# Layer norm inside the place-and-relate pass split between the Vector and Scalar engines, with the square reduction and the normalised result taken over by ScalarE

A Trainium2 kernel in raw Bass, reviewed for correctness before it was run.

## The reference

~~~python
import numpy as np
import jax
import jax.numpy as jnp
def _softmax(x, axis=-1):
    return jax.nn.softmax(x, axis=axis)
def _gelu(x):
    return jax.nn.gelu(x, approximate=True)
def _silu(x):
    return jax.nn.silu(x)
def _sigmoid(x):
    return jax.nn.sigmoid(x)
def _layernorm(x, axis=-1, eps=1e-05):
    m = jnp.mean(x, axis=axis, keepdims=True)
    v = jnp.var(x, axis=axis, keepdims=True)
    return (x - m) / jnp.sqrt(v + eps)
def _scatter_add(tgt, idx, src, axis=0):
    return tgt.at[idx].add(src)
def _segment_sum(src, seg, n):
    return jax.ops.segment_sum(src, seg, n)
kernel_name = 'mk_gnn_resnorm_d4_gnn_r32_1c2ccd'
def setup_inputs(seed: int=0):
    np.random.seed(seed)
    _w = jnp.asarray
    def _rec_inputs():
        import jax
        import jax.numpy as jnp
        _gk = jax.random.key(seed)
        x = -0.000202 + 1 * jax.random.normal(jax.random.fold_in(_gk, 1), (50000, 64), jnp.float32)
        src = jax.random.randint(jax.random.fold_in(_gk, 2), (50000,), 0, 50000, jnp.int32)
        dst = jnp.minimum((50000 * jax.random.uniform(jax.random.fold_in(_gk, 3), (50000,)) ** 2.0).astype(jnp.int32), 49999)
        _o = jnp.argsort(dst, stable=True)
        src = src[_o]
        dst = dst[_o]
        edge_type_8 = jax.random.randint(jax.random.fold_in(_gk, 13), (50000,), 0, 8, jnp.int32)
        edge_weight1 = jax.random.uniform(jax.random.fold_in(_gk, 14), (50000, 1), jnp.float32, 0.0, 0.999999)
        return (x, src, dst, edge_type_8, edge_weight1)
    x, src, dst, edge_type_8, edge_weight1 = _rec_inputs()
    def _L0_gnn_setup():
        import jax, jax.numpy as jnp
        import numpy as np
        N_NODES = 3125
        N_EDGES = 50000
        D_FEAT = 64
        key = jax.random.key(seed)
        k1, k2 = jax.random.split(key)
        x = jax.random.normal(k1, (N_NODES, D_FEAT), dtype=jnp.float32)
        edge_index = jax.random.randint(k2, (2, N_EDGES), 0, N_NODES, dtype=jnp.int64)
        return {'x': x, 'edge_index': edge_index}
    _L0_gnn_all = _L0_gnn_setup()
    _L0_gnn_in = {k: v for k, v in _L0_gnn_all.items() if k in ()}
    del _L0_gnn_all
    def _L1_gnn_setup():
        import jax, jax.numpy as jnp
        import numpy as np
        N_NODE = 50000
        N_EDGE = 31250
        IN_CH = 64
        HID_CH = 64
        NUM_REL = 8
        key = jax.random.key(seed)
        k1, k2, k3, k4 = jax.random.split(key, 4)
        x = jax.random.normal(k1, (N_NODE, IN_CH), dtype=jnp.float32)
        W = jax.random.normal(k2, (NUM_REL, IN_CH, HID_CH), dtype=jnp.float32)
        edge_index = jax.random.randint(k3, (2, N_EDGE), 0, N_NODE, dtype=jnp.int64)
        rel = jax.random.randint(k4, (N_EDGE,), 0, NUM_REL, dtype=jnp.int64)
        return {'x': x, 'W': W, 'edge_index': edge_index, 'rel': rel, 'num_node': N_NODE, 'num_edge': N_EDGE}
    _L1_gnn_all = _L1_gnn_setup()
    _L1_gnn_in = {k: v for k, v in _L1_gnn_all.items() if k in ('W',)}
    del _L1_gnn_all
    def _L2_gnn_setup():
        import jax, jax.numpy as jnp
        import numpy as np
        N_NODES = 50000
        N_EDGES = 25000
        NODE_NF = 64
        HIDDEN_NF = 128
        def _linear_params(key, fan_in, fan_out):
            kw, kb = jax.random.split(key)
            bound = 1.0 / np.sqrt(fan_in)
            W = jax.random.uniform(kw, (fan_in, fan_out), minval=-bound, maxval=bound, dtype=jnp.float32)
            b = jax.random.uniform(kb, (fan_out,), minval=-bound, maxval=bound, dtype=jnp.float32)
            return (W, b)
        key = jax.random.key(seed)
        ks = jax.random.split(key, 8)
        h = jax.random.normal(ks[0], (N_NODES, NODE_NF), dtype=jnp.float32)
        row = jax.random.randint(ks[1], (N_EDGES,), 0, N_NODES)
        col = jax.random.randint(ks[2], (N_EDGES,), 0, N_NODES)
        dist = jax.random.uniform(ks[3], (N_EDGES, 1), dtype=jnp.float32)
        eW1, eb1 = _linear_params(ks[4], 2 * NODE_NF + 1, HIDDEN_NF)
        eW2, eb2 = _linear_params(ks[5], HIDDEN_NF, HIDDEN_NF)
        nW1, nb1 = _linear_params(ks[6], HIDDEN_NF + NODE_NF, HIDDEN_NF)
        nW2, nb2 = _linear_params(ks[7], HIDDEN_NF, NODE_NF)
        return {'h': h, 'row': row, 'col': col, 'dist': dist, 'eW1': eW1, 'eb1': eb1, 'eW2': eW2, 'eb2': eb2, 'nW1': nW1, 'nb1': nb1, 'nW2': nW2, 'nb2': nb2}
    _L2_gnn_all = _L2_gnn_setup()
    _L2_gnn_in = {k: v for k, v in _L2_gnn_all.items() if k in ('eW1', 'eb1', 'eW2', 'eb2', 'nW1', 'nb1', 'nW2', 'nb2')}
    del _L2_gnn_all
    def _L3_gnn_setup():
        import jax, jax.numpy as jnp
        import numpy as np
        N = 3125
        E = 50000
        D = 64
        def _gcn_conv(x, src, dst, W, b, n):
            h = x @ W
            deg = jax.ops.segment_sum(jnp.ones(src.shape, x.dtype), dst, num_segments=n)
            dinv = jnp.where(deg > 0, jax.lax.rsqrt(deg), 0.0)
            norm = dinv[src] * dinv[dst]
            msg = h[src] * norm[:, None]
            return jax.ops.segment_sum(msg, dst, num_segments=n) + b
        key = jax.random.key(seed)
        ks = jax.random.split(key, 8)
        s = 1.0 / np.sqrt(D)
        return {'x': jax.random.normal(ks[0], (N, D), dtype=jnp.float32), 'edge_index': jax.random.randint(ks[1], (2, E), 0, N, dtype=jnp.int32), 'W1': jax.random.normal(ks[2], (D, D), dtype=jnp.float32) * s, 'b1': jnp.zeros((D,), dtype=jnp.float32), 'W2': jax.random.normal(ks[3], (D, D), dtype=jnp.float32) * s, 'b2': jnp.zeros((D,), dtype=jnp.float32), 'W_emb': jax.random.normal(ks[4], (D, D), dtype=jnp.float32) * s, 'b_emb': jnp.zeros((D,), dtype=jnp.float32)}
    _L3_gnn_all = _L3_gnn_setup()
    _L3_gnn_in = {k: v for k, v in _L3_gnn_all.items() if k in ('W1', 'b1', 'W2', 'b2', 'W_emb', 'b_emb')}
    del _L3_gnn_all
    return {'x': x, 'src': src, 'dst': dst, 'edge_type_8': edge_type_8, 'edge_weight1': edge_weight1, 'L1_gnn_W': _L1_gnn_in['W'], 'L2_gnn_eW1': _L2_gnn_in['eW1'], 'L2_gnn_eb1': _L2_gnn_in['eb1'], 'L2_gnn_eW2': _L2_gnn_in['eW2'], 'L2_gnn_eb2': _L2_gnn_in['eb2'], 'L2_gnn_nW1': _L2_gnn_in['nW1'], 'L2_gnn_nb1': _L2_gnn_in['nb1'], 'L2_gnn_nW2': _L2_gnn_in['nW2'], 'L2_gnn_nb2': _L2_gnn_in['nb2'], 'L3_gnn_W1': _L3_gnn_in['W1'], 'L3_gnn_b1': _L3_gnn_in['b1'], 'L3_gnn_W2': _L3_gnn_in['W2'], 'L3_gnn_b2': _L3_gnn_in['b2'], 'L3_gnn_W_emb': _L3_gnn_in['W_emb'], 'L3_gnn_b_emb': _L3_gnn_in['b_emb']}
def reference(x, src, dst, edge_type_8, edge_weight1, L1_gnn_W, L2_gnn_eW1, L2_gnn_eb1, L2_gnn_eW2, L2_gnn_eb2, L2_gnn_nW1, L2_gnn_nb1, L2_gnn_nW2, L2_gnn_nb2, L3_gnn_W1, L3_gnn_b1, L3_gnn_W2, L3_gnn_b2, L3_gnn_W_emb, L3_gnn_b_emb):
    import jax
    import jax.numpy as jnp
    def _L0_gnn_ref(x, edge_index):
        import jax, jax.numpy as jnp
        import numpy as np
        N_NODES = 3125
        N_EDGES = 50000
        D_FEAT = 64
        row, col = (edge_index[0], edge_index[1])
        n = x.shape[0]
        deg = jax.ops.segment_sum(jnp.ones(row.shape[0], dtype=x.dtype), row, num_segments=n)
        deg_inv_sqrt = jnp.where(deg > 0, jax.lax.rsqrt(jnp.maximum(deg, 1.0)) * jnp.where(deg > 0, 1.0, 0.0), 0.0)
        deg_inv_sqrt = jnp.where(deg > 0, jax.lax.rsqrt(jnp.maximum(deg, 1.0)), 0.0)
        norm = deg_inv_sqrt[row] * deg_inv_sqrt[col]
        msgs = x[col] * norm[:, None]
        out = jax.ops.segment_sum(msgs, row, num_segments=n)
        return out
    def _L1_gnn_ref(x, W, edge_index, rel, num_node, num_edge):
        import jax, jax.numpy as jnp
        import numpy as np
        N_NODE = 50000
        N_EDGE = 31250
        IN_CH = 64
        HID_CH = 64
        NUM_REL = 8
        src = edge_index[0, :num_edge]
        dst = edge_index[1, :num_edge]
        r = rel[:num_edge]
        xw = jnp.einsum('ni,rih->rnh', x, W)
        transformed = xw[r, src]
        out = jax.ops.segment_sum(transformed, dst, num_segments=num_node)
        return out
    def _L2_gnn_ref(h, row, col, dist, eW1, eb1, eW2, eb2, nW1, nb1, nW2, nb2):
        import jax, jax.numpy as jnp
        import numpy as np
        N_NODES = 50000
        N_EDGES = 25000
        NODE_NF = 64
        HIDDEN_NF = 128
        def _linear_params(key, fan_in, fan_out):
            kw, kb = jax.random.split(key)
            bound = 1.0 / np.sqrt(fan_in)
            W = jax.random.uniform(kw, (fan_in, fan_out), minval=-bound, maxval=bound, dtype=jnp.float32)
            b = jax.random.uniform(kb, (fan_out,), minval=-bound, maxval=bound, dtype=jnp.float32)
            return (W, b)
        edge_in = jnp.concatenate([h[row], h[col], dist], axis=1)
        e = jax.nn.silu(edge_in @ eW1 + eb1)
        e = jax.nn.silu(e @ eW2 + eb2)
        agg = jax.ops.segment_sum(e, row, num_segments=h.shape[0])
        node_in = jnp.concatenate([h, agg], axis=1)
        out = jax.nn.silu(node_in @ nW1 + nb1) @ nW2 + nb2
        return out
    def _L3_gnn_ref(x, edge_index, W1, b1, W2, b2, W_emb, b_emb):
        import jax, jax.numpy as jnp
        import numpy as np
        N = 3125
        E = 50000
        D = 64
        def _gcn_conv(x, src, dst, W, b, n):
            h = x @ W
            deg = jax.ops.segment_sum(jnp.ones(src.shape, x.dtype), dst, num_segments=n)
            dinv = jnp.where(deg > 0, jax.lax.rsqrt(deg), 0.0)
            norm = dinv[src] * dinv[dst]
            msg = h[src] * norm[:, None]
            return jax.ops.segment_sum(msg, dst, num_segments=n) + b
        n = x.shape[0]
        loop = jnp.arange(n, dtype=edge_index.dtype)
        src = jnp.concatenate([edge_index[0], loop])
        dst = jnp.concatenate([edge_index[1], loop])
        h = jax.nn.relu(_gcn_conv(x, src, dst, W1, b1, n))
        out = _gcn_conv(h, src, dst, W2, b2, n)
        return out + (x @ W_emb + b_emb)
    edge_index = jnp.stack([src, dst])
    x = _layernorm(x + _L0_gnn_ref(x, edge_index), axis=-1)
    x = _layernorm(x + _L1_gnn_ref(x, L1_gnn_W, edge_index, edge_type_8, 50000, 50000), axis=-1)
    x = _layernorm(x + _L2_gnn_ref(x, src, dst, edge_weight1, L2_gnn_eW1, L2_gnn_eb1, L2_gnn_eW2, L2_gnn_eb2, L2_gnn_nW1, L2_gnn_nb1, L2_gnn_nW2, L2_gnn_nb2), axis=-1)
    x = _layernorm(x + _L3_gnn_ref(x, edge_index, L3_gnn_W1, L3_gnn_b1, L3_gnn_W2, L3_gnn_b2, L3_gnn_W_emb, L3_gnn_b_emb), axis=-1)
    return x
_drawn_inputs = setup_inputs
def setup_inputs(seed=0):
    import zlib
    import numpy as np
    out = dict(_drawn_inputs(seed))
    spreads = {'L3_gnn_b1': (0.0, 0.1), 'L3_gnn_b2': (0.0, 0.1), 'L3_gnn_b_emb': (0.0, 0.1)}
    factors = {'edge_weight1': 8.0,
     'L2_gnn_eW1': 3.441,
     'L2_gnn_eb1': 8.0,
     'L2_gnn_eW2': 3.321,
     'L2_gnn_eb2': 8.0,
     'L2_gnn_nb1': 4.553}
    for name, (base, spread) in spreads.items():
        noise = np.random.default_rng([zlib.crc32(name.encode()), seed]).standard_normal(out[name].shape)
        drawn = base * np.exp(spread * noise) if base else spread * noise
        out[name] = jnp.asarray(drawn.astype(out[name].dtype))
    for name, factor in factors.items():
        out[name] = (out[name] * factor).astype(out[name].dtype)
    return out
~~~

## The kernel before

This version passed the check below.

Parts that the change does not touch are left out, as marked.

~~~python
import itertools
import numpy as np
import concourse.bass as bass
from concourse import mybir
from contextlib import ExitStack
F32 = mybir.dt.float32
F16 = mybir.dt.float16
BF16 = mybir.dt.bfloat16
I32 = mybir.dt.int32
U16 = mybir.dt.uint16
ALU = mybir.AluOpType
ACT = mybir.ActivationFunctionType
AX = mybir.AxisListType
P = 128
N = 50000
D = 64
HID = 128
REL = 8
QUAD = 4
QUADS = 98
ROUNDS = QUADS // 2
QE = QUAD * P
FULLQ = N // QE
RESTQ = N - FULLQ * QE
T = QUADS * QUAD
NR = P * T
PADKEY = NR - 1
NA = NR + P
CH = 28
CHUNKS = T // CH
CROUNDS = CHUNKS // 2
CW = CH * D
LASTP = P - 1
LASTT = N - LASTP * T
EPS = 1e-5
XPARTS = 8
XC = T // XPARTS
XW = XC * D
PIECE = NA * D // P // 32
HOTS = 2
GS = 16
GROUPS = 49
STEPS = GS * GROUPS
BL = 8
BH = 49
BANKS = 49
RING = 4
SLOTS = 8
UNIT = 28
PARTS = 7
PARTT = T // PARTS
PART = T // QUAD
UQ = UNIT // QUAD
HELD = 128
BATCHES = T // SLOTS
def bc(ap, shape):
    return ap.to_broadcast(shape)
def flip128(nc, out, a, ident):
# ... lines 59 to 79 left out
def edge_pass(nc, label, K, sources, key, sums, width, kind, zero=(), weights=None, degrees=False):
    ng = len(sources)
    nt = len(sums)
    with ExitStack() as ctx:
        def sb(name, shape, dt=F32):
            return ctx.enter_context(nc.sbuf_tensor(f"{label}_{name}", shape, dt))
        def ps(name, shape):
            return ctx.enter_context(nc.psum_tensor(f"{label}_{name}", shape, F32))
# ... lines 88 to 157 left out
        def _(sp):
            def clear_piece(i):
                for table in zero:
                    flat = table.rearrange("(p t) f -> p (t f)", p=P)
                    piece = flat.shape[1] // (ROUNDS - 1)
                    sp.dma_start(flat[:, bass.ds(i * piece, piece)], K["zero"][:, 0:piece]).then_inc(s_zero, 16)
            def load_weights(q, h, part):
                sp.dma_start(ew[h][0:1, 0:part],
                             weights["ew"][bass.ds(q * QE, part)].rearrange("(a n) -> a n", a=1)
# ... lines 167 to 183 left out
        def _(pool):
# ... lines 185 to 205 left out
            def body(i, first, last):
                for h in range(2):
# ... lines 208 to 212 left out
                    if not last:
# ... lines 214 to 216 left out
                        elif kind == "mlp":
                            pool.wait_ge(s_pt, q + 1)
                        else:
                            pool.wait_ge(s_sum, q + 1)
# ... lines 221 to 322 left out
        def _(pe):
# ... lines 324 to 330 left out
            def body(i, first, last):
                for h in range(2):
# ... lines 333 to 339 left out
                    if kind == "mlp":
                        if not (first and h == 0):
                            pe.wait_ge(s_ht, q)
                        for j in range(QUAD):
                            last_mm = flip128(nc, p_t[:, j * P:(j + 1) * P], rows[h][:, j, :],
                                                          K["ident"][:, :])
                        last_mm.then_inc(s_pt, 1)
                        pe.wait_ge(s_ht, q + 1)
                        pe.wait_ge(s_ew[h], 16 * (i + 1))
# ... lines 349 to 399 left out
        def _(act):
# ... lines 401 to 405 left out
            def body(i, first, last):
                for h in range(2):
# ... lines 408 to 414 left out
                    if kind == "mlp":
                        act.wait_ge(s_pt, q + 1)
                        if not (first and h == 0):
                            act.wait_ge(s_p1, q)
# ... lines 419 to 422 left out
                        nc.scalar.activation(e1[:, :], p_1[:, :], ACT.Silu,
                                             bias=weights["b1"][:, 0:1]).then_inc(s_e1, 1)
                        act.wait_ge(s_b2, q + 1)
                        if not (first and h == 0):
# ... lines 427 to 436 left out
def prepare(nc, K, src, dst, rel, x, xp):
    with ExitStack() as ctx:
        def sb(name, shape, dt=F32):
            return ctx.enter_context(nc.sbuf_tensor(f"pre_{name}", shape, dt))
# ... lines 441 to 455 left out
        p_t = [ctx.enter_context(nc.psum_tensor(f"pre_p_t{k}", [P, QUAD, P], F32)) for k in range(3)]
# ... lines 457 to 503 left out
        def _(dve):
# ... lines 505 to 529 left out
            for n, name in enumerate(("src", "dst", "rel")):
                dve.wait_ge(s_pt, n + 1)
                nc.vector.tensor_copy(K[name][:, :, :], p_t[n][:, :, 0:QUADS]).then_inc(s_v, 1)
                v += 1
                if n < 2:
# ... lines 535 to 550 left out
                    nc.vector.tensor_tensor(high[:, :, :], high[:, :, :], below[:, :, :],
                                            ALU.subtract).then_inc(s_v, 1)
                    nc.vector.scalar_tensor_tensor(out=low[:, :, :], in0=below[:, :, :],
                                                   scalar=float(T), in1=low[:, :, :],
# ... lines 555 to 582 left out
        def _(pe):
            pe.wait_ge(s_const, 10)
            for n in range(3):
                pe.wait_ge(s_rawf, n + 1)
                for j in range(QUAD):
                    mm = flip128(nc, p_t[n][:, j, 0:QUADS], rawf[n][:, j * P:(j + 1) * P],
                                             K["ident"][0:QUADS, 0:QUADS])
                mm.then_inc(s_pt, 1)
        @block.scalar
        def _(act):
# ... lines 593 to 599 left out
class Sorter:
# ... lines 601 to 702 left out
    def dve_prefix(self, dve):
        nc, K = self.nc, self.K
        dve.wait_ge(self.sem("counts"), PARTS)
        self.step(dve, nc.vector.tensor_reduce(self.total[:, :], self.counts.rearrange("p t l -> p l t"),
                                               AX.X, ALU.add))
        nc.vector.tensor_reduce(self.row[:, :], self.total[:, :], AX.X, ALU.add).then_inc(self.sem("row"), 1)
    def pe_base(self, pe):
        pe.wait_ge(self.sem("row"), 1)
# ... lines 711 to 826 left out
    def dve_unit(self, dve, u):
# ... lines 828 to 830 left out
        m = 8 * u
        dve.wait_ge(self.sem("rank"), UQ * (u + 1))
        dve.wait_ge(self.sem("found"), UQ * (u + 1))
        nc.vector.tensor_tensor(self.found[:, :, :, :],
                                self.p_v[u % len(self.p_v)][:, 0:UNIT * 2 * BL].rearrange("p (t c l) -> p t c l", c=2, l=BL),
                                bc(self.unit_low(u).unsqueeze(2), [P, UNIT, 2, BL]), ALU.mult).then_inc(s_pos, 1)
        dve.wait_ge(s_pos, m + 1)
        nc.vector.tensor_reduce(self.first[:, :, :], self.found[:, :, :, :], AX.X, ALU.add).then_inc(s_pos, 1)
        dve.wait_ge(s_pos, m + 2)
        nc.vector.scalar_tensor_tensor(out=self.pos[:, :], in0=self.first[:, :, 0], scalar=256.0,
                                       in1=self.rank[:, part], op0=ALU.mult, op1=ALU.add).then_inc(s_pos, 1)
        dve.wait_ge(s_pos, m + 3)
        nc.vector.tensor_tensor(self.posi[:, :], self.pos[:, :], self.first[:, :, 1], ALU.add).then_inc(s_pos, 1)
# ... lines 844 to 896 left out
def order_sources(nc, K, sort, x, y, zero):
    with ExitStack() as ctx:
        def sb(name, shape, dt=F32):
            return ctx.enter_context(nc.sbuf_tensor(f"s_{name}", shape, dt))
        def ps(name, shape):
            return ctx.enter_context(nc.psum_tensor(f"s_{name}", shape, F32))
        def sem(name):
            return sort.sem(name)
        HC = CH // 2
# ... lines 906 to 910 left out
        NX = 4
        LAG = 2
# ... lines 913 to 937 left out
        HCHUNKS = T // HC
# ... lines 939 to 966 left out
        def _(dve):
# ... lines 968 to 996 left out
            for q in range(QUADS):
# ... lines 998 to 1001 left out
                if q == 5:
                    dve.wait_ge(s_root, 1)
                    nc.vector.reciprocal(degree[:, :], degree[:, :]).then_inc(s_degree, 1)
                    dve.wait_ge(s_degree, 2)
                    nc.vector.tensor_tensor(K["dis"][:, :], degree[:, :], present[:, :], ALU.mult).then_inc(s_degree, 1)
# ... lines 1007 to 1056 left out
def stair_pass(nc, label, K, order, column, source, sums, fresh=None, sort=None):
    with ExitStack() as ctx:
        def sb(name, shape, dt=F32):
            return ctx.enter_context(nc.sbuf_tensor(f"{label}_{name}", shape, dt))
        def ps(name, shape):
            return ctx.enter_context(nc.psum_tensor(f"{label}_{name}", shape, F32))
# ... lines 1063 to 1136 left out
        def _(dve):
# ... lines 1138 to 1159 left out
            for g in range(GROUPS):
                if g >= 2:
                    dve.wait_ge(s_group, g - 1)
                nc.vector.tensor_tensor(hot[g % 2][:, :, :], bc(nodes[:, 0:P].unsqueeze(1), [P, GS, P]),
                                        bc(order["keys"][:, g * GS:(g + 1) * GS].unsqueeze(2), [P, GS, P]),
                                        ALU.is_equal).then_inc(s_hot, 1)
                tiles = dve.value_load(order["gates"][0:1, g, 0:1], min_val=1, max_val=T)
# ... lines 1167 to 1238 left out
            act.sem_inc(s_free, RING)
            for m in range(BANKS):
                r = m % RING
                done = act.value_load(order["banks"][0:1, m:m + 1], min_val=1, max_val=GROUPS)
                act.wait_ge(s_group, done)
                if m >= RING:
                    act.wait_ge(s_store[r], 16 * (m // RING))
                nc.scalar.copy(stage[r][:, :], ring[:, r * 512:(r + 1) * 512]).then_inc(s_stage, 1)
                act.wait_ge(s_stage, m + 1)
                nc.scalar.copy(ring[:, r * 512:(r + 1) * 512], blank[:, :]).then_inc(s_free, 1)
                act.dma_start(to[:, m * 512:(m + 1) * 512], stage[r][:, :]).then_inc(s_store[r], 16)
            for r in range(RING):
                act.wait_ge(s_store[r], 16 * ((BANKS - 1 - r) // RING + 1))
        inner.close()
        if sort is not None:
            sems += list(sort.s.values())
            sort.forget()
        clear(nc, sems)
def place_and_relate(nc, K, sort, x, agg, x1, xw, wall):
    with ExitStack() as ctx:
        def sb(name, shape, dt=F32):
            return ctx.enter_context(nc.sbuf_tensor(f"d_{name}", shape, dt))
        def ps(name, shape):
            return ctx.enter_context(nc.psum_tensor(f"d_{name}", shape, F32))
        sems = []
        def sem(name):
            sems.append(K["semaphore"](f"relate_{name}"))
            return sems[-1]
        WIDE = REL * D
        part_h = [sb(f"part_h{r}", [P, UNIT, BH], BF16) for r in range(2)]
        part_l = [sb(f"part_l{r}", [P, UNIT, BL], BF16) for r in range(2)]
        got_x = [sb(f"got_x{h}", [P, CH, D]) for h in range(2)]
        got_a = [sb(f"got_a{h}", [P, CH, D]) for h in range(2)]
        value = sb("value", [P, CH, D])
        cent = sb("cent", [P, CH, D])
        sq = sb("sq", [P, CH, D])
        result = [sb(f"result{h}", [P, CH, D]) for h in range(2)]
        mean = sb("mean", [P, CH])
        var = sb("var", [P, CH])
        std = sb("std", [P, CH])
        rstd = sb("rstd", [P, CH])
        xt = [sb(f"xt{h}", [P, 2, P]) for h in range(2)]
        stage = [sb(f"stage{r}", [P, QUAD, WIDE]) for r in range(3)]
        p_k = [ps("p_k", [P, QUAD, P])]
        p_ht = [ps("p_ht", [P, QUAD, P])]
        p_v = [ps("p_v", [P, 512])]
        p_t = ps("p_t", [P, 2, P])
        NW = 4
        p_w = [ps(f"p_w{r}", [P, WIDE]) for r in range(NW)]
        sort.digits(sb)
        sort.placing(sb, lambda t: part_h[t // UNIT % 2][:, t % UNIT, :], lambda u: part_l[u % 2][:, :, :],
                     p_k, p_ht, p_v)
        s_in = [sem(f"in{h}") for h in range(2)]
        s_out = [sem(f"out{h}") for h in range(2)]
        s_store = [sem(f"store{r}") for r in range(3)]
        s_v = sem("v")
        s_value = sem("value")
        s_w = sem("w")
        s_c = sem("c")
        s_sq = sem("sq")
        s_var = sem("var")
        s_std = sem("std")
        s_done = sem("done")
        s_pt = sem("pt")
        s_xt = sem("xt")
        s_pw = sem("pw")
        s_ed = sem("ed")
        s_ea = sem("ea")
        s_put = K["slots_dma"]
        before = K["landed"]()
        inner = ctx.enter_context(ExitStack())
        block = inner.enter_context(nc.Block())
        to = xw.rearrange("(p t r) f -> p (t r f)", p=P, r=REL)
        SLOTS_ALL = CHUNKS * UQ
        by_dve = 1
        def evacuated(eng, m):
            if m % QUAD < by_dve:
                eng.wait_ge(s_ed, m // QUAD * by_dve + m % QUAD + 1)
            else:
                eng.wait_ge(s_ea, m // QUAD * (QUAD - by_dve) + m % QUAD - by_dve + 1)
        @block.gpsimd
        def _(pool):
            for t in range(T):
                sort.pool_put(pool, t, s_put, before)
            for r in range(SLOTS):
                pool.wait_ge(s_put[r], before + 16 * (T // SLOTS))
        @block.sync
        def _(sp):
            def load(c):
                h = c % 2
                if c >= 2:
                    sp.wait_ge(s_value, c - 1)
                for got, of in ((got_x, x), (got_a, agg)):
                    sp.dma_start(got[h][:, :, :].rearrange("p t f -> p (t f)"), chunk_of(of, c)).then_inc(s_in[h], 16)
            load(0)
            load(1)
            for c in range(CHUNKS + 1):
                for n in range(UQ):
                    s = (c - 1) * UQ + n
                    if n == 2 and 1 <= c and c + 1 < CHUNKS:
                        load(c + 1)
                    if n == 0 and c >= 1:
                        sp.wait_ge(s_done, c)
                        sp.dma_start(chunk_of(x1, c - 1), result[(c - 1) % 2][:, :, :].rearrange("p t f -> p (t f)")
                                     ).then_inc(s_out[(c - 1) % 2], 16)
                    if s >= 1:
                        w = s - 1
                        sp.wait_ge(s_ed, by_dve * (w + 1))
                        sp.wait_ge(s_ea, (QUAD - by_dve) * (w + 1))
                        sp.dma_start(to[:, w * QUAD * WIDE:(w + 1) * QUAD * WIDE],
                                     stage[w % 3][:, :, :].rearrange("p t f -> p (t f)")).then_inc(s_store[w % 3], 16)
            w = SLOTS_ALL - 1
            sp.wait_ge(s_ed, by_dve * (w + 1))
            sp.wait_ge(s_ea, (QUAD - by_dve) * (w + 1))
            sp.dma_start(to[:, w * QUAD * WIDE:(w + 1) * QUAD * WIDE],
                         stage[w % 3][:, :, :].rearrange("p t f -> p (t f)")).then_inc(s_store[w % 3], 16)
            for r in range(3):
                sp.wait_ge(s_store[r], 16 * ((SLOTS_ALL - 1 - r) // 3 + 1))
            for h in range(2):
                sp.wait_ge(s_out[h], 16 * (CHUNKS // 2))
        @block.vector
        def _(dve):
            def hots(u):
                if u >= 2:
                    dve.wait_ge(sort.sem("pht"), UQ * (u - 1))
                sort.hots(u * UNIT, UNIT, part_h[u % 2][:, :, :], part_l[u % 2][:, :, :]
                          ).then_inc(sort.sem("onehot"), 1)
            def norm(c, n):
                h = c % 2
                if n == 0:
                    dve.wait_ge(s_in[h], 32 * (c // 2 + 1))
                    if c >= 1:
                        dve.wait_ge(s_c, c)
                    nc.vector.tensor_tensor(value[:, :, :], got_a[h][:, :, :],
                                            bc(K["dis"][:, c * CH:(c + 1) * CH].unsqueeze(2), [P, CH, D]), ALU.mult
                                            ).then_inc(s_v, 1)
                if n == 1:
                    dve.wait_ge(s_v, c + 1)
                    nc.vector.tensor_tensor(value[:, :, :], value[:, :, :], got_x[h][:, :, :], ALU.add
                                            ).then_inc(s_value, 1)
                if n == 2:
                    dve.wait_ge(s_value, c + 1)
                    nc.vector.tensor_reduce(mean[:, :], value[:, :, :], AX.X, ALU.add).then_inc(s_w, 1)
                    dve.wait_ge(s_w, 3 * c + 1)
                    nc.vector.tensor_scalar(mean[:, :], mean[:, :], 1.0 / D, None, ALU.mult).then_inc(s_w, 1)
                if n == 3:
                    dve.wait_ge(s_w, 3 * c + 2)
                    if c >= 1:
                        dve.wait_ge(s_done, c)
                    nc.vector.tensor_tensor(cent[:, :, :], value[:, :, :], bc(mean[:, :].unsqueeze(2), [P, CH, D]),
                                            ALU.subtract).then_inc(s_c, 1)
                if n == 5:
                    dve.wait_ge(s_sq, c + 1)
                    nc.vector.tensor_reduce(var[:, :], sq[:, :, :], AX.X, ALU.add).then_inc(s_var, 1)
                if n == 6:
                    dve.wait_ge(s_std, c + 1)
                    nc.vector.reciprocal(rstd[:, :], std[:, :]).then_inc(s_w, 1)
                    dve.wait_ge(s_w, 3 * c + 3)
                    if c >= 2:
                        dve.wait_ge(s_pt, UQ * (c - 1))
                        dve.wait_ge(s_out[h], 16 * (c // 2))
                    nc.vector.tensor_tensor(result[h][:, :, :], cent[:, :, :],
                                            bc(rstd[:, :].unsqueeze(2), [P, CH, D]), ALU.mult).then_inc(s_done, 1)
            def evacuate(w):
                if w >= 3:
                    dve.wait_ge(s_store[w % 3], 16 * (w // 3))
                for k in range(by_dve):
                    m = w * QUAD + k
                    dve.wait_ge(s_pw, m + 1)
                    nc.vector.tensor_copy(stage[w % 3][:, k, :], p_w[m % NW][:, :]).then_inc(s_ed, 1)
            sort.dve_digits(dve)
            hots(0)
            sort.dve_payload(dve)
            for c in range(CHUNKS + 1):
                for n in range(UQ):
                    s = (c - 1) * UQ + n
                    if c < CHUNKS:
                        sort.dve_rank(dve, c * UQ + n)
                    if n == 0 and c >= 1:
                        sort.dve_unit(dve, c - 1)
                    if n == 2 and c + 1 < CHUNKS:
                        hots(c + 1)
                    if c < CHUNKS:
                        norm(c, n)
                    if s >= 1:
                        evacuate(s - 1)
            evacuate(SLOTS_ALL - 1)
        @block.tensor
        def _(pe):
            def flips(s):
                c, n = s // UQ, s % UQ
                if n == 0:
                    pe.wait_ge(s_done, c + 1)
                if s >= 1:
                    pe.wait_ge(s_xt, s)
                for k in range(2):
                    t = n * QUAD + 2 * k
                    mm = flip128(nc, p_t[:, k, :], result[c % 2][:, t:t + 2, :].rearrange("p t f -> p (t f)"),
                                 K["ident"][:, :])
                mm.then_inc(s_pt, 1)
            def products(w):
                pe.wait_ge(s_xt, w + 1)
                for k in range(QUAD):
                    m = w * QUAD + k
                    if m >= NW:
                        evacuated(pe, m - NW)
                    half = (k % 2) * D
                    nc.tensor.matmul(p_w[m % NW][:, :], xt[w % 2][half:half + D, k // 2, :], wall[half:half + D, :],
                                     start=True, stop=True).then_inc(s_pw, 1)
            for c in range(CHUNKS + 1):
                for n in range(UQ):
                    q = c * UQ + n
                    s = (c - 1) * UQ + n
                    if c < CHUNKS:
                        if n == 0:
                            pe.wait_ge(sort.sem("onehot"), c + 1)
                        sort.pe_spread(pe, q)
                    if 1 <= q <= QUADS:
                        sort.pe_lookup(pe, q - 1)
                    if s >= 0:
                        flips(s)
                    if s >= 1:
                        products(s - 1)
            products(SLOTS_ALL - 1)
        @block.scalar
        def _(act):
            def evacuate(w):
                if w >= 3:
                    act.wait_ge(s_store[w % 3], 16 * (w // 3))
                for k in range(by_dve, QUAD):
                    m = w * QUAD + k
                    act.wait_ge(s_pw, m + 1)
                    nc.scalar.copy(stage[w % 3][:, k, :], p_w[m % NW][:, :]).then_inc(s_ea, 1)
            for c in range(CHUNKS + 1):
                for n in range(UQ):
                    s = (c - 1) * UQ + n
                    if c < CHUNKS:
                        sort.act_hott(act, c * UQ + n)
                    if s >= 0:
                        act.wait_ge(s_pt, s + 1)
                        if s >= 2:
                            act.wait_ge(s_pw, QUAD * (s - 1))
                        nc.scalar.copy(xt[s % 2][:, :, :], p_t[:, :, :]).then_inc(s_xt, 1)
                    if s >= 1:
                        evacuate(s - 1)
                    if c < CHUNKS and n == 4:
                        act.wait_ge(s_c, c + 1)
                        nc.scalar.activation(sq[:, :, :], cent[:, :, :], ACT.Square).then_inc(s_sq, 1)
                    if c < CHUNKS and n == 5:
                        act.wait_ge(s_var, c + 1)
                        nc.scalar.activation(std[:, :], var[:, :], ACT.Sqrt, scale=1.0 / D, bias=K["eps"][:, 0:1]
                                             ).then_inc(s_std, 1)
            evacuate(SLOTS_ALL - 1)
        inner.close()
        clear(nc, sems + list(sort.s.values()))
        sort.forget()
def node_pass(nc, label, K, kind, ins, outs, weights=None, copy=None):
    dense = kind in ("mlp", "conv1", "conv2")
    conv = kind in ("conv1", "conv2")
    normed = kind != "conv1"
    NQ = CH // QUAD
    NS = 2 * NQ
    with ExitStack() as ctx:
        def sb(name, shape, dt=F32):
            return ctx.enter_context(nc.sbuf_tensor(f"{label}_{name}", shape, dt))
        def ps(name, shape):
            return ctx.enter_context(nc.psum_tensor(f"{label}_{name}", shape, F32))
        sems = []
        def sem(name):
            sems.append(K["semaphore"](f"node_{name}"))
            return sems[-1]
        widths = [t.shape[1] for t in ins]
        late = 1 if kind == "conv2" else 0
        early = len(ins) - late
        got = [[sb(f"in{n}_{h}", [P, CH, w]) for h in range(2)] for n, w in enumerate(widths)]
        result = [[sb(f"out{n}_{h}", [P, CH, D]) for h in range(2)] for n in range(len(outs))]
        value = [sb(f"value{h}", [P, CH, D]) for h in range(2)]
        s_in = [sem(f"in{h}") for h in range(2)]
        s_late = [sem(f"late{h}") for h in range(2)]
        s_out = [sem(f"out{h}") for h in range(2)]
        s_turn = sem("turn")
        s_tail = sem("tail")
        s_done = sem("done")
        s_v = sem("v")
        s_w = sem("w")
        s_value = sem("value")
        s_c = sem("c")
        s_sq = sem("sq")
        s_var = sem("var")
        s_std = sem("std")
        s_x3 = sem("x3")
        cent = [sb(f"cent{h}", [P, CH, D]) for h in range(2)]
        sq = sb("sq", [P, CH, D])
        mean = sb("mean", [P, CH])
        var = sb("var", [P, CH])
        std = sb("std", [P, CH])
        rstd = [sb(f"rstd{h}", [P, CH]) for h in range(2)]
        if dense:
            s_z = sem("z")
            s_pt = sem("pt")
            s_t = sem("t")
            s_p = sem("p")
# ... lines 1541 to 1544 left out
            XQ = QE if kind == "conv2" else QE // 2
# ... lines 1546 to 1561 left out
        def _(sp):
# ... lines 1563 to 1568 left out
            def store(c, h):
                sp.wait_ge(s_done, c + 1)
                for n, table in enumerate(outs):
                    of = result[n][h][:, :, :].rearrange("p t f -> p (t f)")
                    if kind != "conv2":
                        sp.dma_start(chunk_of(table, c), of).then_inc(s_out[h], 16)
                        continue
                    full, tail = table
                    to = full[0:LASTP * T, :].rearrange("(p t) f -> p (t f)", p=LASTP)
                    sp.dma_start(to[0:112, bass.ds(c * CW, CW)], of[0:112, :]).then_inc(s_out[h], 16)
                    sp.dma_start(to[112:LASTP, bass.ds(c * CW, CW)], of[112:LASTP, :]).then_inc(s_out[h], 16)
                    sp.dma_start(tail.rearrange("(a t) f -> a (t f)", a=1)[:, bass.ds(c * CW, CW)],
                                 of[LASTP:P, :]).then_inc(s_out[h], 16)
                if copy is not None:
                    sp.dma_start(chunk_of(copy, c), of).then_inc(s_out[h], 16)
            for h in range(2):
                load(h, h, range(early), s_in)
# ... lines 1586 to 1588 left out
            def body(i, first, last):
                for h in range(2):
# ... lines 1591 to 1601 left out
                    if late and not last:
                        sp.wait_ge(s_pt, (c + 1) * NQ)
                        load(c + 2, h, range(early, len(ins)), s_late)
            rounds(sp, CROUNDS, body)
            store(CHUNKS - 1, 1)
            for h in range(2):
                sp.wait_ge(s_out[h], 16 * stores * CROUNDS)
            if copy is not None:
                sp.wait_ge(s_tail, 16)
# ... lines 1611 to 1616 left out
        def _(dve):
            def scale_of(name, c):
                return bc(K[name][:, bass.ds(c * CH, CH)].unsqueeze(2), [P, CH, D])
            def before(i, k, first):
# ... lines 1621 to 1631 left out
                elif kind == "norm":
                    nc.vector.tensor_tensor(value[h][:, :, :], g[0], g[1], ALU.add).then_inc(s_value, 1)
                else:
                    if k >= 2:
                        dve.wait_ge(s_pt, (c - 1) * NQ)
                    v = z[h][:, :, :]
                    nc.vector.tensor_tensor(v, g[0], g[1], ALU.add).then_inc(s_v, 1)
                    dve.wait_ge(s_v, c + 1)
                    nc.vector.tensor_tensor(v, v, scale_of("dinv", c), ALU.mult).then_inc(s_z, 1)
            def means(c, h):
                nc.vector.tensor_reduce(mean[:, :], value[h][:, :, :], AX.X, ALU.add).then_inc(s_w, 1)
                dve.wait_ge(s_w, 3 * c + 1)
                nc.vector.tensor_scalar(mean[:, :], mean[:, :], 1.0 / D, None, ALU.mult).then_inc(s_w, 1)
            def center(c, h, first):
                dve.wait_ge(s_w, 3 * c + 2)
                if kind != "mlp" and not first:
                    dve.wait_ge(s_done, c - 1)
                nc.vector.tensor_tensor(cent[h][:, :, :], value[h][:, :, :],
                                        bc(mean[:, :].unsqueeze(2), [P, CH, D]), ALU.subtract).then_inc(s_c, 1)
            def variance(c):
                dve.wait_ge(s_sq, c + 1)
                nc.vector.tensor_reduce(var[:, :], sq[:, :, :], AX.X, ALU.add).then_inc(s_var, 1)
            def scale(c, h):
                dve.wait_ge(s_std, c + 1)
                nc.vector.reciprocal(rstd[h][:, :], std[:, :]).then_inc(s_w, 1)
            def norm(c, h, written):
                dve.wait_ge(s_w, 3 * c + 3)
                if written is not None:
                    dve.wait_ge(s_out[h], 16 * stores * written)
                nc.vector.tensor_tensor(result[0][h][:, :, :], cent[h][:, :, :],
                                        bc(rstd[h][:, :].unsqueeze(2), [P, CH, D]), ALU.mult).then_inc(s_x3, 1)
            def scaled(c, h):
                dve.wait_ge(s_x3, c + 1)
                nc.vector.tensor_tensor(result[1][h][:, :, :], result[0][h][:, :, :],
                                        scale_of("dinv", c), ALU.mult).then_inc(s_done, 1)
            def out_of(i, k, first):
                m, c, h, b, n = place(i, k)
                part = slice(n * QUAD, (n + 1) * QUAD)
                if n == 0:
                    dve.wait_ge(s_in[h], 16 * early * (i + 1))
                    if not first:
                        dve.wait_ge(s_c, c - 1)
                dve.wait_ge(s_q, m + 1)
                nc.vector.tensor_tensor(value[h][:, part, :], p_o[b][:, 0:QUAD, :], got[0][h][:, part, :],
# ... lines 1676 to 1689 left out
            def body(i, first, last):
# ... lines 1691 to 1699 left out
                for h in range(2):
                    c = i * 2 + h
                    if not normed:
# ... lines 1703 to 1705 left out
                        if not first:
                            dve.wait_ge(s_out[h], 16 * stores * i)
                        nc.vector.tensor_tensor(result[0][h][:, :, :], value[h][:, :, :],
                                                scale_of("dinv", c), ALU.mult).then_inc(s_done, 1)
                        continue
                    if dense:
# ... lines 1712 to 1730 left out
        def _(pool):
            if not normed:
                return
            def body(i, first, last):
                for h in range(2):
                    c = i * 2 + h
                    if kind == "mlp":
                        pool.wait_ge(s_c, c + 1)
                        pool.sem_inc(s_turn, 1)
                        nc.gpsimd.tensor_tensor(sq[:, :, :], cent[h][:, :, :], cent[h][:, :, :], ALU.mult
                                                ).then_inc(s_sq, 1)
                        continue
                    pool.wait_ge(s_w, 3 * c + 3)
                    pool.wait_ge(s_c, c + 1)
                    if not first:
                        pool.wait_ge(s_out[h], 16 * stores * i)
                    pool.sem_inc(s_turn, 1)
                    nc.gpsimd.tensor_tensor(result[0][h][:, :, :], cent[h][:, :, :],
                                            bc(rstd[h][:, :].unsqueeze(2), [P, CH, D]), ALU.mult
                                            ).then_inc(s_done, 1)
            rounds(pool, CROUNDS, body)
        @block.scalar
        def _(act):
            def square(c, h):
                if kind == "mlp":
                    return
                act.wait_ge(s_c, c + 1)
                nc.scalar.activation(sq[:, :, :], cent[h][:, :, :], ACT.Square).then_inc(s_sq, 1)
            def root(c):
                act.wait_ge(s_var, c + 1)
                nc.scalar.activation(std[:, :], var[:, :], ACT.Sqrt, scale=1.0 / D,
                                     bias=K["eps"][:, 0:1]).then_inc(s_std, 1)
            def to_sbuf(i, k, first):
                m, c, h, b, n = place(i, k)
                act.wait_ge(s_pt, m + 1)
                if not (first and k < NQ):
                    act.wait_ge(s_q, m + 1 - NQ)
# ... lines 1768 to 1770 left out
            def out_of(i, k, first):
                m, c, h, b, n = place(i, k)
                act.wait_ge(s_q, m + 1)
                if n == 0 and not (first and k < NS):
                    act.wait_ge(s_c if normed else s_done, c - 1)
                nc.scalar.activation(value[h][:, n * QUAD:(n + 1) * QUAD, :], p_o[b][:, 0:QUAD, :],
                                     ACT.Relu if kind == "conv1" else ACT.Copy).then_inc(s_o, 1)
            def body(i, first, last):
# ... lines 1779 to 1783 left out
                for k in range(NS):
# ... lines 1785 to 1787 left out
                    if kind == "mlp":
# ... lines 1789 to 1791 left out
                        nc.scalar.activation(u[b][:, :], p_1[b][:, :], ACT.Silu,
                                             bias=weights["b1"][:, 0:1]).then_inc(s_u, 1)
                    if conv and not (first and k == 0):
                        out_of(i, k - 1, first)
# ... lines 1796 to 1809 left out
        def _(pe):
            if not dense:
                return
            def flip(i, k, first):
# ... lines 1814 to 1824 left out
                for j in range(0, QUAD, 2):
# ... lines 1826 to 1832 left out
                    if kind == "mlp":
                        for jj in (j, j + 1):
                            mm = flip128(nc, p_a[b][:, slot(jj)], got[1][h][:, n * QUAD + jj, :], K["ident"][:, :])
                mm.then_inc(s_pt, 1)
            def first_product(i, k, first):
                m, c, h, b, n = place(i, k)
# ... lines 1839 to 1882 left out
def gnn(nc, x, src, dst, rel, ew, W, eW1, eb1, eW2, eb2, nW1, nb1, nW2, nb2, W1, b1, W2, b2, We, be, out):
    def table(name, rows=NR, width=D):
        return nc.dram_tensor(name, [rows, width], F32, kind="Internal").ap()
# ... lines 1886 to 1894 left out
    listing = {n: nc.dram_tensor(f"list_{n}", [NR, 4], I32, kind="Internal").ap() for n in ("S", "D")}
# ... lines 1896 to 1900 left out
    with ExitStack() as ctx:
        def sb(name, shape, dt=F32):
            return ctx.enter_context(nc.sbuf_tensor(name, shape, dt))
        K = {name: sb(name, shape) for name, shape in (
# ... lines 1905 to 1909 left out
        def semaphore(name):
            if name not in semaphores:
                semaphores[name] = ctx.enter_context(nc.semaphore(name))
            return semaphores[name]
        K["semaphore"] = semaphore
        K["slots_dma"] = [semaphore(f"slot{r}") for r in range(SLOTS)]
# ... lines 1916 to 1982 left out
_INS = ["x", "src", "dst", "edge_type_8", "edge_weight1", "L1_gnn_W", "L2_gnn_eW1", "L2_gnn_eb1",
        "L2_gnn_eW2", "L2_gnn_eb2", "L2_gnn_nW1", "L2_gnn_nb1", "L2_gnn_nW2", "L2_gnn_nb2",
        "L3_gnn_W1", "L3_gnn_b1", "L3_gnn_W2", "L3_gnn_b2", "L3_gnn_W_emb", "L3_gnn_b_emb"]
def kernel(**inputs):
# ... lines 1987 to 1992 left out
    for name in _INS:
# ... lines 1994 to 1997 left out
        args.append(nc.dram_tensor(f"in_{name}", a.shape, _mybir.dt.from_np(a.dtype), kind="ExternalInput").ap())
    args.append(nc.dram_tensor("out_x", (N, D), F32, kind="ExternalOutput").ap())
# ... lines 2000 to 2003 left out
~~~

## The change

The pass that places sorted slots and multiplies by the relation weights also normalises `x + dis * agg`. The change takes the centring, the square reduction and the final scaling off VectorE. ScalarE now forms the squared deviations with `Square`, a per-row bias of minus the mean and `accum_out`. It then writes the result as `value * rstd + shift` with `Identity`, half a chunk per step. `value`, `mean`, `rstd` and `shift` become double buffers so that VectorE can prepare chunk c+1 while ScalarE finishes chunk c, and `cent` and the large `sq` disappear.

~~~diff
--- before.py
+++ after.py
@@ -1268,16 +1268,16 @@
         part_h = [sb(f"part_h{r}", [P, UNIT, BH], BF16) for r in range(2)]
         part_l = [sb(f"part_l{r}", [P, UNIT, BL], BF16) for r in range(2)]
         got_x = [sb(f"got_x{h}", [P, CH, D]) for h in range(2)]
         got_a = [sb(f"got_a{h}", [P, CH, D]) for h in range(2)]
-        value = sb("value", [P, CH, D])
-        cent = sb("cent", [P, CH, D])
-        sq = sb("sq", [P, CH, D])
+        value = [sb(f"value{h}", [P, CH, D]) for h in range(2)]
+        sq = sb("sq", [P, D])
+        shift = [sb(f"shift{h}", [P, CH]) for h in range(2)]
         result = [sb(f"result{h}", [P, CH, D]) for h in range(2)]
-        mean = sb("mean", [P, CH])
+        mean = [sb(f"mean{h}", [P, CH]) for h in range(2)]
         var = sb("var", [P, CH])
         std = sb("std", [P, CH])
-        rstd = sb("rstd", [P, CH])
+        rstd = [sb(f"rstd{h}", [P, CH]) for h in range(2)]
         xt = [sb(f"xt{h}", [P, 2, P]) for h in range(2)]
         stage = [sb(f"stage{r}", [P, QUAD, WIDE]) for r in range(3)]
         p_k = [ps("p_k", [P, QUAD, P])]
         p_ht = [ps("p_ht", [P, QUAD, P])]
@@ -1293,12 +1293,11 @@
         s_store = [sem(f"store{r}") for r in range(3)]
         s_v = sem("v")
         s_value = sem("value")
         s_w = sem("w")
-        s_c = sem("c")
-        s_sq = sem("sq")
         s_var = sem("var")
         s_std = sem("std")
+        s_rstd = sem("rstd")
         s_done = sem("done")
         s_pt = sem("pt")
         s_xt = sem("xt")
         s_pw = sem("pw")
@@ -1366,40 +1365,27 @@
             def norm(c, n):
                 h = c % 2
                 if n == 0:
                     dve.wait_ge(s_in[h], 32 * (c // 2 + 1))
-                    if c >= 1:
-                        dve.wait_ge(s_c, c)
-                    nc.vector.tensor_tensor(value[:, :, :], got_a[h][:, :, :],
+                    if c >= 2:
+                        dve.wait_ge(s_done, c - 1)
+                    nc.vector.tensor_tensor(value[h][:, :, :], got_a[h][:, :, :],
                                             bc(K["dis"][:, c * CH:(c + 1) * CH].unsqueeze(2), [P, CH, D]), ALU.mult
                                             ).then_inc(s_v, 1)
                 if n == 1:
                     dve.wait_ge(s_v, c + 1)
-                    nc.vector.tensor_tensor(value[:, :, :], value[:, :, :], got_x[h][:, :, :], ALU.add
+                    nc.vector.tensor_tensor(value[h][:, :, :], value[h][:, :, :], got_x[h][:, :, :], ALU.add
                                             ).then_inc(s_value, 1)
                 if n == 2:
                     dve.wait_ge(s_value, c + 1)
-                    nc.vector.tensor_reduce(mean[:, :], value[:, :, :], AX.X, ALU.add).then_inc(s_w, 1)
-                    dve.wait_ge(s_w, 3 * c + 1)
-                    nc.vector.tensor_scalar(mean[:, :], mean[:, :], 1.0 / D, None, ALU.mult).then_inc(s_w, 1)
-                if n == 3:
-                    dve.wait_ge(s_w, 3 * c + 2)
-                    if c >= 1:
-                        dve.wait_ge(s_done, c)
-                    nc.vector.tensor_tensor(cent[:, :, :], value[:, :, :], bc(mean[:, :].unsqueeze(2), [P, CH, D]),
-                                            ALU.subtract).then_inc(s_c, 1)
+                    nc.vector.tensor_reduce(mean[h][:, :], value[h][:, :, :], AX.X, ALU.add).then_inc(s_w, 1)
+                    dve.wait_ge(s_w, 2 * c + 1)
+                    nc.vector.tensor_scalar(mean[h][:, :], mean[h][:, :], -1.0 / D, None, ALU.mult).then_inc(s_w, 1)
                 if n == 5:
-                    dve.wait_ge(s_sq, c + 1)
-                    nc.vector.tensor_reduce(var[:, :], sq[:, :, :], AX.X, ALU.add).then_inc(s_var, 1)
-                if n == 6:
                     dve.wait_ge(s_std, c + 1)
-                    nc.vector.reciprocal(rstd[:, :], std[:, :]).then_inc(s_w, 1)
-                    dve.wait_ge(s_w, 3 * c + 3)
-                    if c >= 2:
-                        dve.wait_ge(s_pt, UQ * (c - 1))
-                        dve.wait_ge(s_out[h], 16 * (c // 2))
-                    nc.vector.tensor_tensor(result[h][:, :, :], cent[:, :, :],
-                                            bc(rstd[:, :].unsqueeze(2), [P, CH, D]), ALU.mult).then_inc(s_done, 1)
+                    nc.vector.reciprocal(rstd[h][:, :], std[:, :]).then_inc(s_rstd, 1)
+                    dve.wait_ge(s_rstd, 2 * c + 1)
+                    nc.vector.tensor_tensor(shift[h][:, :], mean[h][:, :], rstd[h][:, :], ALU.mult).then_inc(s_rstd, 1)
             def evacuate(w):
                 if w >= 3:
                     dve.wait_ge(s_store[w % 3], 16 * (w // 3))
                 for k in range(by_dve):
@@ -1468,8 +1454,31 @@
                 for k in range(by_dve, QUAD):
                     m = w * QUAD + k
                     act.wait_ge(s_pw, m + 1)
                     nc.scalar.copy(stage[w % 3][:, k, :], p_w[m % NW][:, :]).then_inc(s_ea, 1)
+            def squares(c, part):
+                h = c % 2
+                if part == 0:
+                    act.wait_ge(s_w, 2 * c + 2)
+                    if c >= 1:
+                        act.wait_ge(s_rstd, 2 * c)
+                for t in range(part * CH // 2, (part + 1) * CH // 2):
+                    op = nc.scalar.activation(sq[:, :], value[h][:, t, :], ACT.Square, bias=mean[h][:, t:t + 1],
+                                              accum_out=var[:, t:t + 1])
+                if part == 1:
+                    op.then_inc(s_var, 1)
+            def results(c, part):
+                h = c % 2
+                if part == 0:
+                    act.wait_ge(s_rstd, 2 * c + 2)
+                    if c >= 2:
+                        act.wait_ge(s_pt, UQ * (c - 1))
+                        act.wait_ge(s_out[h], 16 * (c // 2))
+                for t in range(part * CH // 2, (part + 1) * CH // 2):
+                    op = nc.scalar.activation(result[h][:, t, :], value[h][:, t, :], ACT.Identity,
+                                              scale=rstd[h][:, t:t + 1], bias=shift[h][:, t:t + 1])
+                if part == 1:
+                    op.then_inc(s_done, 1)
             for c in range(CHUNKS + 1):
                 for n in range(UQ):
                     s = (c - 1) * UQ + n
                     if c < CHUNKS:
@@ -1480,15 +1489,16 @@
                             act.wait_ge(s_pw, QUAD * (s - 1))
                         nc.scalar.copy(xt[s % 2][:, :, :], p_t[:, :, :]).then_inc(s_xt, 1)
                     if s >= 1:
                         evacuate(s - 1)
+                    if c < CHUNKS and n in (3, 4):
+                        squares(c, n - 3)
                     if c < CHUNKS and n == 4:
-                        act.wait_ge(s_c, c + 1)
-                        nc.scalar.activation(sq[:, :, :], cent[:, :, :], ACT.Square).then_inc(s_sq, 1)
-                    if c < CHUNKS and n == 5:
                         act.wait_ge(s_var, c + 1)
                         nc.scalar.activation(std[:, :], var[:, :], ACT.Sqrt, scale=1.0 / D, bias=K["eps"][:, 0:1]
                                              ).then_inc(s_std, 1)
+                    if c < CHUNKS and n in (5, 6):
+                        results(c, n - 5)
             evacuate(SLOTS_ALL - 1)
         inner.close()
         clear(nc, sems + list(sort.s.values()))
         sort.forget()
~~~

## The check

The check is the build for the chip, then a run in the instruction-level simulator with its race detector on. The run must end, and the outputs must be finite and agree with the reference within bounds. The ways it can end:

A. it passes
B. a data race: two accesses to the same memory (SBUF, PSUM or DRAM) that nothing orders, a PSUM bank conflict among them
C. a semaphore race: a wait that different increments can meet, or an increment or clear that is not ordered with a wait and can change what the wait sees
D. deadlock or hang: instructions wait on each other for ever, whether the build finds the cycle, the simulator stops, or the run times out
E. NaN or inf turns up in an output or on the way
F. wrong values: finite, but they differ from the reference by more than the check allows
G. a read of memory that was never written or still holds another tile's data, or an access out of bounds
H. the build refuses the kernel: no space, an operand or instruction that the hardware rules do not allow, or a check of the builder such as low-precision accumulation
I. the chip stops the program with an error

## The review, before the run

**`value[h]`.** VectorE writes it at n = 0 and 1, and ScalarE reads it in `squares` and `results`. Before rewriting, VectorE runs `dve.wait_ge(s_done, c - 1)`. That count means chunks 0..c-2 are finished, and c-2 is the last user of this half. The readers start from `act.wait_ge(s_w, 2 * c + 2)`, which follows the add through `s_value`. Safe.

**`mean[h]`, `rstd[h]`, `shift[h]`.** VectorE writes all three. The same `s_done` wait at n = 0 covers ScalarE's reads from c-2. The `shift` product waits for the reciprocal with `s_rstd >= 2c+1`. Its read of `mean` is ordered by `s_w`, then `s_var`, then `s_std`. Safe.

**`var` and `std`.** Both are single buffers. `act.wait_ge(s_rstd, 2 * c)` before `squares(c, 0)` means the reciprocal of c-1 has read `std`. That reciprocal itself waited for `s_std`, so the square root of c-1 has also read `var`. All 28 columns are written (0..13, then 14..27) before `s_var` rises on the last one. Earlier operations in the loop carry no increment. ScalarE is a strict FIFO, and PE's flips already rely on a last-operation increment.

**`result[h]`.** `results(c, 0)` waits for `s_pt >= 7(c-1)`, the flips of c-2. It also waits for `s_out[h] >= 16*(c//2)`, the store of c-2. PE and the store still wait on `s_done`, now incremented once per chunk by ScalarE after column 27. Safe.

**Counts.** `s_w` rises by 2 per chunk and the waits are 2c+1 and 2c+2; no 3c form remains in this function. `s_rstd` rises by 2 per chunk and the waits are 2c, 2c+1 and 2c+2. `s_var`, `s_std` and `s_done` rise by 1. Each has one producer engine, so no foreign increment can meet a wait. `s_c` and `s_sq` have no users left here. `s_rstd` is in `sems` and is cleared.

**Deadlock.** By (c, n):
- ScalarE (c,3) needs VectorE (c,2).
- VectorE (c,5) needs ScalarE (c,4).
- ScalarE (c,5) needs VectorE's norm at (c,5), which stands before its evacuation.
- PE flips at (c+1,0) need ScalarE (c,6).
- ScalarE's `s_pt` wait at (c+1,0) comes after its own (c,6).
- PE products at (c,5) need VectorE's evacuation at (c,4), which is earlier.

The store of c-2 stands at SP (c-1,0), before it is needed at (c,5). For c = 0 and c = 14 the guards drop the missing work. No cycle found.

**Space and operands.** `cent` and the large `sq` (7168 bytes per partition each) go. One more `value` and a 256-byte `sq` come, so SBUF use falls and PSUM is unchanged. Bias and scale are fp32 `[P, 1]` columns, which the Trainium skill's ScalarE page (Activation LUTs) allows per partition for `func(scale * in + bias)`.

**Numerics.** `mean` holds minus the mean, so `Square` sees x - m. `shift` = -m * rstd gives (x - m) * rstd. The variance is still the sum of squared deviations over D, plus eps under the root. `accum_out` is assumed to overwrite rather than add to `var`; nothing in the shown code initialises `var`.

**Least trust: `sq[:, :]`.** Twenty-eight `Square` operations per chunk write the same 64 columns with no wait between them. This is a write after write on one engine. Nobody reads `sq`, and ScalarE is in-order, so neither the value nor a reader can go wrong. The Trainium skill's VectorE page reports same-engine read after write as the stale case, and no such read exists here. A detector that demanded a semaphore for same-engine overwrites would object. Older code here also waits before overwriting a tile its own engine has read (`cent` on `s_done`), so the doubt is not fully closed.

Chances: A 0.60, B 0.29, C 0.01, D 0.03, E 0.01, F 0.02, G 0.01, H 0.03, I 0.00.

Forecast: A

## The result

The version failed with a data race.

~~~text
RaceCondition: Single-core race (core 0)
WRITE(d_sq) without proper synchronization with prior op WRITE(d_sq) which is Activation instruction #282, but this WRITE is only synchronized with Activation instructions through #280.
Prior Instruction I-31286 : ACT Activation wait:S[relate_w]>=2 out=[dt.float32@d_sq_set:[[64, 128], [1, 64]], dt.float32@d_var_set:[[28, 128], [1, 1]]] in=[dt.float32@d_value0_set:[[1792, 128], [1, 64]], dt.float32@d_mean0_set:[[28, 128], [1, 1]], 1, 0] func=ActivationFunctionType.Square 
Current Instruction I-31287 : ACT Activation out=[dt.float32@d_sq_set:[[64, 128], [1, 64]], dt.float32@d_var_set+1:[[28, 128], [1, 1]]] in=[dt.float32@d_value0_set+64:[[1792, 128], [1, 64]], dt.float32@d_mean0_set+1:[[28, 128], [1, 1]], 1, 0] func=ActivationFunctionType.Square 
Prior Instruction Traceback:
  File 
~~~

## The repair

A later version passed the same check. Against the failing version:

~~~diff
--- before.py
+++ after.py
@@ -1264,19 +1264,19 @@
         def sem(name):
             sems.append(K["semaphore"](f"relate_{name}"))
             return sems[-1]
         WIDE = REL * D
         part_h = [sb(f"part_h{r}", [P, UNIT, BH], BF16) for r in range(2)]
         part_l = [sb(f"part_l{r}", [P, UNIT, BL], BF16) for r in range(2)]
         got_x = [sb(f"got_x{h}", [P, CH, D]) for h in range(2)]
         got_a = [sb(f"got_a{h}", [P, CH, D]) for h in range(2)]
         value = [sb(f"value{h}", [P, CH, D]) for h in range(2)]
-        sq = sb("sq", [P, D])
+        sq = sb("sq", [P, CH, D])
         shift = [sb(f"shift{h}", [P, CH]) for h in range(2)]
         result = [sb(f"result{h}", [P, CH, D]) for h in range(2)]
         mean = [sb(f"mean{h}", [P, CH]) for h in range(2)]
         var = sb("var", [P, CH])
         std = sb("std", [P, CH])
         rstd = [sb(f"rstd{h}", [P, CH]) for h in range(2)]
         xt = [sb(f"xt{h}", [P, 2, P]) for h in range(2)]
         stage = [sb(f"stage{r}", [P, QUAD, WIDE]) for r in range(3)]
         p_k = [ps("p_k", [P, QUAD, P])]
@@ -1456,19 +1456,19 @@
                     act.wait_ge(s_pw, m + 1)
                     nc.scalar.copy(stage[w % 3][:, k, :], p_w[m % NW][:, :]).then_inc(s_ea, 1)
             def squares(c, part):
                 h = c % 2
                 if part == 0:
                     act.wait_ge(s_w, 2 * c + 2)
                     if c >= 1:
                         act.wait_ge(s_rstd, 2 * c)
                 for t in range(part * CH // 2, (part + 1) * CH // 2):
-                    op = nc.scalar.activation(sq[:, :], value[h][:, t, :], ACT.Square, bias=mean[h][:, t:t + 1],
+                    op = nc.scalar.activation(sq[:, t, :], value[h][:, t, :], ACT.Square, bias=mean[h][:, t:t + 1],
                                               accum_out=var[:, t:t + 1])
                 if part == 1:
                     op.then_inc(s_var, 1)
             def results(c, part):
                 h = c % 2
                 if part == 0:
                     act.wait_ge(s_rstd, 2 * c + 2)
                     if c >= 2:
                         act.wait_ge(s_pt, UQ * (c - 1))
~~~

## Which parts matter

Each of these was run through the same check:

- only the part of the repair at lines 1273 to 1273 (from `sq = sb("sq", [P, D])`) of the failing version: was refused by the build ("AssertionError: activation free size mismatch: AP[0] has 1792 elements per partition, AP[1] has 64 elements per partition /   line 1982, in gnn: place_and_relate(nc, K, sorts["D"], xp, agg0, x1, xw, wall) /   line 1449, in place_and_relate: @block.scalar")
- only the part of the repair at lines 1465 to 1465 (from `op = nc.scalar.activation(sq[:, :], value[h][:, t, :], ACT.Square, bia`) of the failing version: was refused by the build ("IndexError: too many indices for AP: access pattern is 2-dimensional, but 3 were indexed /   line 1982, in gnn: place_and_relate(nc, K, sorts["D"], xp, agg0, x1, xw, wall) /   line 1449, in place_and_relate: @block.scalar")

## Why

**The fault.** The change replaced one whole-chunk `Square` with 28 `Square` instructions per chunk, one per column `t`. All of them send their elementwise output to one scratch row: `sq = sb("sq", [P, D])`, written as `nc.scalar.activation(sq[:, :], value[h][:, t, :], ACT.Square, ...)`. Within one call of `squares` the loop has no wait between trips. Only the last instruction of part 1 carries an increment, `op.then_inc(s_var, 1)`. So within a call each `Square` after the first overwrites the 64 columns that the one before it wrote, and no semaphore orders the two writes.

**The message.** The prior instruction waits for `S[relate_w]>=2`, which is `act.wait_ge(s_w, 2 * c + 2)` with c = 0. It reads `d_value0_set` with no offset and writes `d_var_set` with no offset, so it is t = 0. The current instruction reads `d_value0_set+64` and `d_mean0_set+1`, writes `d_var_set+1` and carries no wait, so it is t = 1. Both outputs list `d_sq_set:[[64, 128], [1, 64]]`, the same bytes.

The prior write is Activation instruction #282, while the current one is "only synchronized with Activation instructions through #280". The detector therefore does not accept issue order on ScalarE as ordering these two writes. The report falls on the first pair of `Square` instructions in the pass.

The other outputs of these instructions do not overlap. `var[:, t:t + 1]` is a different column on every trip.

**The repair.** It widens `sq` to `[P, CH, D]` and writes `sq[:, t, :]`, so the 28 instructions of a chunk write 28 disjoint rows. This is a cure: the conflicting access is gone, and nothing is hidden from the check.

The next chunk reuses row t, but that reuse is ordered. `act.wait_ge(s_rstd, 2 * c)` follows the reciprocal of chunk c-1, which waited for `s_std`. The square root behind `s_std` waited for `s_var`, which the last `Square` of chunk c-1 raises. The repaired version passed, so one increment on the last instruction of a run was enough here for the detector to cover the earlier ones.

Both changed lines belong to the repair and neither works alone. The wider tile alone leaves an output of 28 × 64 = 1792 elements against an input of 64, and the build refuses it with "activation free size mismatch". The indexed write alone puts three indices on a two-dimensional tile, and the build refuses that with "too many indices for AP". These two runs show that the lines depend on each other; they never reached the detector.

The double buffers, the `s_w` and `s_rstd` counts, `results` and the numerics are untouched by the repair and passed with it.

**Cost and alternatives.** The tile grows from 256 to 7168 bytes per partition, the size of the old `sq`. Keeping the small tile and adding an increment and a wait between successive `Square` instructions should also order the writes; not run.

**Not settled.** The run ended at the race, so the failing version's output values are not shown. What Activation instructions #280 and #281 are is not shown either.

## On a chip

Probably only the checker objects: no line shown reads `sq`, so it does not matter which overlapping write lands last, and the sums go to disjoint columns of `var`. This rests on the code and was not run on a chip. The Trainium skill's VectorE page (DVE Perf Modes) does measure stale same-engine reads without a semaphore, one of them of a ScalarE accumulator output, so the same pattern on a buffer that is read could do harm.

## The review in hindsight

The review found the cause and chose another letter. It named `sq[:, :]` as the place of least trust, said that 28 `Square` operations "write the same 64 columns with no wait between them", gave B 0.29 and forecast A.

The step that went wrong is letting "Nobody reads `sq`, and ScalarE is in-order, so neither the value nor a reader can go wrong." settle the forecast. That argues about harm to values. The check runs a race detector, and its case is two accesses to the same memory that nothing orders, whether or not a reader follows. The review named the detector that would object and gave it the smaller weight.

The printed code spoke for such a detector. In `stair_pass`, `act.wait_ge(s_stage, m + 1)` stands between two ScalarE copies, the first reading a part of `ring` and the second overwriting it. In the version before the change, `dve.wait_ge(s_done, c)` stands before VectorE overwrites `cent`, which VectorE itself last read. The review cited the second of these and still left the forecast at A.

The rest of its account of `value`, `mean`, `rstd`, `shift`, `var`, `std`, `result` and the semaphore counts agrees with the repaired version passing unchanged in those parts.

## What to carry to other kernels

When one instruction over a large tile is split into a loop of small ones, check every output of the loop body, including an output that is only thrown away. If successive trips write the same bytes with no semaphore between them, the race detector can object even on one engine, as it did here on ScalarE, and even if nobody reads the bytes. Giving each trip its own slice removes the conflict within the loop; then check that the next use of the slices waits on something that follows the last trip's increment.
